# A change to a kernel

A Trainium2 kernel in raw Bass. Each change is traced through the code before it is run; then its result is given, and at the end why.

## The inputs

From the reference program:

~~~python
kernel_name = 'mk_conv_preact_d2_conv_nhwc128_db3f7d'
~~~

The reference program's inputs, by name, type and shape:

~~~text
x: float32 [64, 56, 56, 128]
L0_conv_qkv_w: float32 [128, 384]
L0_conv_qkv_b: float32 [384]
L0_conv_proj_w: float32 [128, 128]
L0_conv_proj_b: float32 [128]
L1_conv_qkv_w: float32 [128, 384]
L1_conv_qkv_b: float32 [384]
L1_conv_proj_w: float32 [128, 128]
L1_conv_proj_b: float32 [128]
L1_conv_bias_table: float32 [169, 4]
~~~

## The kernel

This version passes the check below. Parts that the changes do not touch are left out, as marked.

~~~python
from contextlib import ExitStack
import concourse.bass as bass
from concourse import mybir
F32 = mybir.dt.float32
ACT = mybir.ActivationFunctionType
ALU = mybir.AluOpType
AX = mybir.AxisListType
IMAGES, SIDE, CH = 64, 56, 128
WS, SHIFT, HEADS, GROUPS = 7, 3, 4, 32
HD = CH // HEADS
N = WS * WS
WPAD = 64
WINS = SIDE // WS
PAIRS = WINS // 2
STRIPS = SIDE // WS
TOK = WINS * N
PITCH = SIDE + SHIFT
ROWS_STRIP = WS * PITCH
IMG = PITCH * PITCH
RING = 3
TOTAL = IMAGES * STRIPS
LAG = 2 * STRIPS
LEAD = 2 * STRIPS
JT = 4
PT = TOK // JT
VW = HD + 1
GN_EPS = 1e-5
TABLE_SIDE = 2 * WS - 1
SCALE = {"A": float(CH) ** -0.5, "B": float(HD) ** -0.5}
STEPS = 2 * TOTAL
ALONE = LAG
HP_ORDER = (1, 0)
SCHEDULE = [(-2, 2, False), (2, ALONE - 2, True), (ALONE - 2, ALONE + 4, False),
# ... lines 34 to 40 left out
        self.n, self.stream, self.strip = n, stream, strip
        self.parity = parity
        self.part = part
# ... lines 44 to 58 left out
def walk(eng, body):
    for lo, hi, looped in SCHEDULE:
        if looped:
            with eng.Fori(0, (hi - lo) // 2) as it:
                for u in (lo, lo + 1):
                    body(*[later(step_at(u + k), it) for k in (-2, -1, 0, 1, 2)])
        else:
            for u in range(lo, hi):
                body(*[step_at(u + k) for k in (-2, -1, 0, 1, 2)])
def at_least(eng, sem, value):
    if not isinstance(value, int) or value > 0:
        eng.wait_ge(sem, value)
def when(eng, value, wanted, body):
    if isinstance(value, int):
        if value == wanted:
            body()
    else:
        with eng.If(value == wanted):
            body()
def ring_at(eng, strip):
    r = strip % (RING * STRIPS)
    gap = IMG - STRIPS * ROWS_STRIP
    if isinstance(strip, int):
        return r * ROWS_STRIP + (r // STRIPS) * gap
    r = eng.snap(r)
    return eng.snap(r * ROWS_STRIP + (r >> 3) * gap).with_bounds(min_val=0, max_val=RING * IMG - gap - ROWS_STRIP)
def rows(ring, off, col, width=SIDE, n=WS):
    v = ring[:, bass.ds(off + col, (n - 1) * PITCH + width)]
    return bass.AP(v.tensor, v.offset, [v.ap[0], [PITCH, n], [1, width]])
X_MEAN, X_VAR = 0, 1
X1_CHAN, X1_MEAN, X1_VAR = 0, 3, 5
def at_time(eng, step, phase, body):
    if step is None or not step.leads:
        return
    if isinstance(step.g, int):
        if STRIPS <= step.g < TOTAL + STRIPS:
            when(eng, step.g % STRIPS, phase, body)
    elif step.part == 1:
        when(eng, step.g & (STRIPS - 1), phase, body)
    else:
        when(eng, step.g, phase + (STRIPS if step.part == 0 else TOTAL), body)
def window_attention_layers(nc, x, qkv_w, qkv_b, proj_w, proj_b, bias_rev, mask, ident_in, group_in, out):
    with ExitStack() as ctx:
        ctx.enter_context(nc.allow_non_contiguous_dma("small loads of biases and the relative bias table"))
        def sb(name, shape):
            return ctx.enter_context(nc.sbuf_tensor(name, shape, F32))
        def sem(name):
            return ctx.enter_context(nc.semaphore(name))
        score_banks = ctx.enter_context(nc.psum_tensor("score_banks", [128, HEADS, 512], F32))
        q_bank, k_bank = [ctx.enter_context(nc.psum_tensor(f"{b}_bank", [128, 512], F32)) for b in ("q", "k")]
        o_banks = ctx.enter_context(nc.psum_tensor("o_banks", [128, 2, 512], F32))
        y_bank = k_bank
        v_bank, ot_bank = o_banks[:, 0, :], o_banks[:, 1, :]
        o_groups = o_banks[:, :, 0:HEADS * 2 * VW].rearrange("p b (g v) -> p b g v", v=VW)
        swap_bank = score_banks[:, 2, :]
        stat_col = swap_bank[:, 508:509]
        ident = sb("ident", [128, 128])
        group_avg = sb("group_avg", [128, 128])
        w_qkv = {s: sb(f"w_qkv_{s}", [CH, 3 * CH]) for s in "AB"}
        w_proj = {s: sb(f"w_proj_{s}", [CH, CH]) for s in "AB"}
        b_qkv = {s: sb(f"b_qkv_{s}", [CH, 3]) for s in "AB"}
        b_proj = {s: sb(f"b_proj_{s}", [CH, 1]) for s in "AB"}
        b_q_scaled = {s: sb(f"b_q_scaled_{s}", [CH, 1]) for s in "AB"}
        mask_tab = sb("mask_tab", [128, 2 * PAIRS * N])
        bias_tab = sb("bias_tab", [128, HEADS * N])
        minus_half = sb("minus_half", [128, 1])
        eps = sb("eps", [128, 1])
        idle_dve = sb("idle_dve", [128, 1])
        zero = sb("zero", [128, 1])
        xr = sb("xr", [128, RING * IMG])
        x1r = sb("x1r", [128, RING * IMG])
# ... lines 130 to 134 left out
        logits = sb("logits", [128, HEADS, PAIRS, N])
        neg_max = sb("neg_max", [128, HEADS, PAIRS])
# ... lines 137 to 144 left out
        bn = {s: sb(f"bn_{s}", [128, STRIPS * 6]) for s in "AB"}
        chan = {s: sb(f"chan_{s}", [128, 2]) for s in "AB"}
        gmean = {s: sb(f"gmean_{s}", [128, 1]) for s in "AB"}
        dev = {s: sb(f"dev_{s}", [128, 1]) for s in "AB"}
        dev2 = {s: sb(f"dev2_{s}", [128, 1]) for s in "AB"}
        spread = {s: sb(f"spread_{s}", [128, 1]) for s in "AB"}
        gvar = {s: sb(f"gvar_{s}", [128, 1]) for s in "AB"}
        grstd = {s: sb(f"grstd_{s}", [128, 1]) for s in "AB"}
        cur_mean = {s: sb(f"cur_mean_{s}", [128, 1]) for s in "AB"}
        cur_rstd = {s: sb(f"cur_rstd_{s}", [128, 1]) for s in "AB"}
# ... lines 155 to 159 left out
        x_swapped = sem("x_swapped")
# ... lines 161 to 167 left out
        scores_done = sem("scores_done")
        biased = sem("biased")
        max_done = sem("max_done")
        shifted = sem("shifted")
        exp_done = sem("exp_done")
# ... lines 173 to 178 left out
        x1_written = sem("x1_written")
        y_swapped, y_staged, y_stored = sem("y_swapped"), sem("y_staged"), sem("y_stored")
        bn_done = {s: sem(f"bn_done_{s}") for s in "AB"}
        chan_done = {s: sem(f"chan_done_{s}") for s in "AB"}
        gmean_mm = {s: sem(f"gmean_mm_{s}") for s in "AB"}
        gmean_out = {s: sem(f"gmean_out_{s}") for s in "AB"}
        spread_out = {s: sem(f"spread_out_{s}") for s in "AB"}
        gvar_mm = {s: sem(f"gvar_mm_{s}") for s in "AB"}
        gvar_out = {s: sem(f"gvar_out_{s}") for s in "AB"}
        pool_step = sem("pool_step")
        stats_cur = {s: sem(f"stats_cur_{s}") for s in "AB"}
        def stat_matmul(pe, s, image):
            at_least(pe, chan_done[s], image + 1)
            nc.tensor.matmul(stat_col, group_avg[:, :], chan[s][:, 0:1], start=True, stop=True)\
                .then_inc(gmean_mm[s], 1)
        def spread_matmul(pe, s, image):
            at_least(pe, spread_out[s], image + 1)
            nc.tensor.matmul(stat_col, group_avg[:, :], spread[s][:, :], start=True, stop=True)\
                .then_inc(gvar_mm[s], 1)
        def mean_copy(act, s, image):
            at_least(act, gmean_mm[s], image + 1)
            nc.scalar.copy(gmean[s][:, :], stat_col).then_inc(gmean_out[s], 1)
        def var_copy(act, s, image):
            at_least(act, gvar_mm[s], image + 1)
            nc.scalar.activation(gvar[s][:, :], stat_col, ACT.Identity, bias=eps[:, :]).then_inc(gvar_out[s], 1)
        def image_before(t):
            return (t >> 3) - 1
        def v_half(step, a):
            src = o_banks[a * WPAD:(a + 1) * WPAD, 0, :].rearrange("p (g h d) -> p g h d", g=4, h=HEADS)
            dst = v_bd[step.parity][a * WPAD:(a + 1) * WPAD].rearrange("p b w h a v -> p (b w) h a v")
            return dst[:, :, :, a, 0:HD], src
        def slot_of(c, parity=0):
            return c % 2 if isinstance(c, int) else parity
        block = ctx.enter_context(nc.Block())
        @block.sync
        def _(sp):
            def chunk(images, k):
                at = k * (TOK * CH)
                return bass.AP(images.tensor, at if isinstance(k, int) else sp.snap(at),
                               [[JT * CH, PT], [1, JT * CH]])
            def load(c, k, slot, swapped):
                src = chunk(x, k)
                if not isinstance(swapped, int):
                    swapped = sp.snap(swapped)
                at_least(sp, x_swapped, swapped)
                sp.dma_start(x_in[slot][:, :], src).then_inc(x_loaded[slot], 16)
            for slot in range(2):
                load(slot, slot, slot, 0)
            sp.dma_start(ident[:, :], ident_in).then_inc(consts_in, 16)
            sp.dma_start(group_avg[:, :], group_in).then_inc(consts_in, 16)
            for s in "AB":
                sp.dma_start(w_qkv[s][:, :], qkv_w[s]).then_inc(consts_in, 16)
                sp.dma_start(w_proj[s][:, :], proj_w[s]).then_inc(consts_in, 16)
                sp.dma_start(b_qkv[s][:, :], qkv_b[s].rearrange("(t p) -> p t", p=CH)).then_inc(consts_in, 16)
                sp.dma_start(b_proj[s][:, :], proj_b[s].rearrange("(p o) -> p o", o=1)).then_inc(consts_in, 16)
            sp.dma_start(mask_tab[:, :], mask).then_inc(consts_in, 16)
            def relative_bias(q):
                first = (WS - 1 - q // WS) * TABLE_SIDE + WS - 1 - q % WS
                src = bass.AP(bias_rev.tensor, bias_rev.offset + first,
                              [[TABLE_SIDE ** 2, 1], [TABLE_SIDE ** 2, HEADS], [TABLE_SIDE, WS], [1, WS]])
                dst = bias_tab[q:q + 1, :].rearrange("p (h a b) -> p h a b", h=HEADS, a=WS)
                sp.dma_start(dst, src).then_inc(bias_in, 16)
            for c in range(2, LEAD + 1):
                load(c, c, c % 2, c - 1)
                if c == 2:
                    sp.wait_ge(buffers_set, 1)
                for q in range((c - 2) * 4, min((c - 1) * 4, N)):
                    relative_bias(q)
            sp.wait_ge(bias_in, N * 16)
            sp.dma_start(bias_tab[WPAD:WPAD + N, :], bias_tab[0:N, :]).then_inc(bias_in, 16)
            def step(before, prev, cur, nxt, after):
                if cur is not None and cur.stream == "A":
                    c = cur.strip + LEAD + 1
                    if isinstance(c, int):
                        if c < TOTAL + LEAD:
                            paired = c < LAG + LEAD
                            load(c, c % TOTAL, c % 2 if paired else 0, c - 1 if paired else c)
                    elif cur.part == 0:
                        load(c, c, 1 - cur.parity, c - 1)
                    else:
                        load(c, c % TOTAL, 0, c)
                if before is not None and before.stream == "B":
                    m = before.strip
                    at_least(sp, y_staged, m + 1)
                    sp.dma_start(chunk(out, m), out_st[:, :]).then_inc(y_stored, 16)
            walk(sp, step)
            sp.wait_ge(y_stored, TOTAL * 16)
        @block.gpsimd
        def _(pool):
            nc.gpsimd.memset(zero[:, :], 0.0)
            nc.gpsimd.memset(minus_half[:, :], -0.5).then_inc(pool_step, 1)
            pool.wait_ge(pool_step, 1)
            def pad_image(ring, img, done, to_low):
                off = img % RING * IMG
                own = SHIFT if to_low else 0
                for r0, c0, n, width, dr, dc in ((own, 0, SIDE, SHIFT, 0, 1), (0, own, SHIFT, SIDE, 1, 0),
                                                 (0, 0, SHIFT, SHIFT, 1, 1)):
                    first = rows(ring, off + r0 * PITCH, c0, width, n)
                    second = rows(ring, off + (r0 + dr * SIDE) * PITCH, c0 + dc * SIDE, width, n)
                    dst, src = (first, second) if to_low else (second, first)
                    nc.gpsimd.tensor_copy(dst, src).then_inc(done, 1)
            def finish_stats(s, img, before):
                pool.wait_ge(gmean_out[s], img + 1)
                nc.gpsimd.tensor_tensor(dev[s][:, :], chan[s][:, 0:1], gmean[s][:, :], ALU.subtract)\
                    .then_inc(pool_step, 1)
                pool.wait_ge(pool_step, before + 1)
                nc.gpsimd.tensor_tensor(dev2[s][:, :], dev[s][:, :], dev[s][:, :], ALU.mult)\
                    .then_inc(pool_step, 1)
                pool.wait_ge(pool_step, before + 2)
                nc.gpsimd.tensor_tensor(spread[s][:, :], dev2[s][:, :], chan[s][:, 1:2], ALU.add)\
                    .then_inc(spread_out[s], 1)
                pool.wait_ge(gvar_out[s], img + 1)
                nc.gpsimd.tensor_tensor(grstd[s][:, :], gvar[s][:, :], minus_half[:, :], ALU.pow)\
                    .then_inc(pool_step, 1)
                pool.wait_ge(pool_step, before + 3)
            def publish(s, normed):
                for to, of in ((cur_mean[s], gmean[s]), (cur_rstd[s], grstd[s])):
                    at_least(pool, norm_done, normed)
                    nc.gpsimd.tensor_tensor(to[:, :], of[:, :], zero[:, :], ALU.add).then_inc(stats_cur[s], 1)
            pool.wait_ge(x_stored, STRIPS)
            pad_image(xr, 0, x_padded, False)
            finish_stats("A", 0, 1)
            publish("A", 0)
            pool.wait_ge(x_stored, 2 * STRIPS)
            pad_image(xr, 1, x_padded, False)
            def image(i, before, a_normed, b_normed):
                finish_stats("A", i + 1, before)
                if b_normed is not None:
                    pool.wait_ge(x1_written, i * STRIPS)
                    pad_image(x1r, i - 1, x1_padded, True)
                    finish_stats("B", i - 1, before + 3)
                publish("A", a_normed)
                if b_normed is not None:
                    publish("B", b_normed)
                pool.wait_ge(x_stored, (i + 3) * STRIPS)
                pad_image(xr, i + 2, x_padded, False)
            image(0, 4, STRIPS, None)
            image(1, 7, 2 * STRIPS, 0)
            with pool.Fori(2, IMAGES) as i:
                image(i, i * 6 + 1, i * 16 - 1, i * 16)
            pool.wait_ge(x1_written, TOTAL)
            pad_image(x1r, IMAGES - 1, x1_padded, True)
            finish_stats("B", IMAGES - 1, IMAGES * 6 + 1)
            publish("B", STEPS - STRIPS)
        @block.scalar
        def _(act):
            act.wait_ge(consts_in, 16 * 11)
            act.wait_ge(buffers_set, 2)
            act.wait_ge(banks_set, 1)
            def store_chunk(c, with_stats, step=None):
                def after_swap(copy, s, image):
                    at_least(act, x_swapped, c + 1)
                    copy(act, s, image)
                if step is not None:
                    at_time(act, step, X1_MEAN, lambda: after_swap(mean_copy, "B", image_before(step.g)))
                    at_time(act, step, X1_VAR, lambda: after_swap(var_copy, "B", image_before(step.g)))
                if with_stats:
                    when(act, c & 7, X_MEAN, lambda: after_swap(mean_copy, "A", image_before(c)))
                    when(act, c & 7, X_VAR, lambda: after_swap(var_copy, "A", image_before(c)))
                dst = rows(xr, ring_at(act, c), 0)
                dst = bass.AP(dst.tensor, dst.offset, [dst.ap[0], [PITCH, WS], [JT, SIDE // JT], [1, JT]])
                src = swap_bank[:, 0:TOK].rearrange("p (j r q) -> p r q j", j=JT, r=WS)
                at_least(act, x_swapped, c + 1)
                nc.scalar.copy(dst, src).then_inc(x_stored, 1)
            def exponentials(st, k):
                at_least(act, shifted, st.n * 2 + k + 1)
                heads = slice(2 * HP_ORDER[k], 2 * HP_ORDER[k] + 2)
                nc.scalar.activation(
                    probs[:, heads].rearrange("p h j k -> p (h j) k")[:, :, 0:N],
                    logits[:, heads].rearrange("p h j k -> p (h j) k"), ACT.Exp).then_inc(exp_done, 1)
            with act.Fori(0, STRIPS) as c:
                store_chunk(c, False)
            with act.Fori(STRIPS, LEAD) as c:
                store_chunk(c, True)
            def step(before, prev, cur, nxt, after):
                if nxt is not None:
                    s = nxt.stream
                    at_least(act, q_done, nxt.n + 1)
                    nc.scalar.activation(q_t[:, :], q_bank[:, 0:TOK], ACT.Identity,
                                         bias=b_q_scaled[s][:, :], scale=SCALE[s]).then_inc(q_copied, 1)
                    at_least(act, k_done, nxt.n + 1)
                    nc.scalar.activation(k_t[:, :], k_bank[:, 0:TOK], ACT.Identity,
                                         bias=b_qkv[s][:, 1:2]).then_inc(k_copied, 1)
                if cur is not None:
                    exponentials(cur, 1)
                if cur is not None and cur.stream == "A":
                    store_chunk(cur.strip + LEAD, True, cur)
                else:
                    at_time(act, cur, X1_MEAN, lambda: mean_copy(act, "B", image_before(cur.g)))
                    at_time(act, cur, X1_VAR, lambda: var_copy(act, "B", image_before(cur.g)))
                if before is not None and before.stream == "B":
                    m = before.strip
                    at_least(act, y_stored, m * 16)
                    at_least(act, y_swapped, m + 1)
                    nc.scalar.copy(out_st[:, :], score_banks[0:PT, 2, :]).then_inc(y_staged, 1)
                if nxt is not None:
                    at_least(act, v_done, nxt.n + 1)
                    nc.scalar.copy(*v_half(nxt, 0)).then_inc(v_copied0, 1)
                if prev is not None:
                    at_least(act, ot_done, prev.n + 1)
                    src = ot_bank.rearrange("p (w q) -> p w q", q=WPAD)[:, :, 0:N]\
                        .rearrange("p w (i j) -> p w i j", j=WS)
                    dst = o_t[:, :].rearrange("p (i w j) -> p w i j", w=WINS, j=WS)
                    nc.scalar.activation(dst, src, ACT.Identity, bias=b_qkv[prev.stream][:, 2:3])\
                        .then_inc(ot_copied, 1)
                if cur is not None:
                    for k, hp in enumerate(HP_ORDER):
                        at_least(act, pt_done, cur.n * 2 + k + 1)
                        src = score_banks[:, hp, :].rearrange("p (b q) -> p b q", q=WPAD)[:, :, 0:N]
                        dst = probs_t[:, hp].rearrange("p a b w q -> p (a b w) q")
                        nc.scalar.copy(dst, src).then_inc(pt_copied, 1)
                if nxt is not None:
                    exponentials(nxt, 0)
            walk(act, step)
        @block.vector
        def _(dve):
# ... lines 395 to 405 left out
            nc.vector.tensor_scalar(b_q_scaled["A"][:, :], b_qkv["A"][:, 0:1], SCALE["A"], None, ALU.mult)
            nc.vector.tensor_scalar(b_q_scaled["B"][:, :], b_qkv["B"][:, 0:1], SCALE["B"], None, ALU.mult)\
# ... lines 408 to 411 left out
            def chunk_stats(c):
                at_least(dve, x_stored, c + 1)
                nc.vector.bn_stats(bn["A"][:, bass.ds((c & 7) * 6, 6)], rows(xr, ring_at(dve, c), 0))\
                    .then_inc(bn_done["A"], 1)
            def channel_stats(s, count):
                at_least(dve, bn_done[s], count)
                nc.vector.memset(idle_dve[:, :], 0.0)
                nc.vector.bn_aggr(chan[s][:, :], bn[s][:, :]).then_inc(chan_done[s], 1)
            for first in (0, STRIPS):
                with dve.Fori(first, first + STRIPS) as c:
                    chunk_stats(c)
                if first == 0:
                    channel_stats("A", STRIPS)
            dve.wait_ge(stats_cur["A"], 2)
            channel_stats("A", 2 * STRIPS)
            def normalise(st):
                s, strip = st.stream, st.strip
                at_least(dve, v_done, st.n - 1)
                img = strip >> 3
                at_least(dve, stats_cur[s], img * 2 + 2)
                at_least(dve, x_padded if s == "A" else x1_padded, img * 3 + 3)
                off = ring_at(dve, strip)
                start = SHIFT * PITCH + SHIFT if s == "A" else 0
                v = rows(xr if s == "A" else x1r, off + start, 0)
                src = bass.AP(v.tensor, v.offset, [v.ap[0], [WS, WINS], [PITCH, WS], [1, WS]])
                dst = xn[st.parity][:, :].rearrange("p (w q) -> p w q", q=WPAD)[:, :, 0:N]\
                    .rearrange("p w (i j) -> p w i j", j=WS)
                nc.vector.tensor_scalar(dst, src, cur_mean[s][:, :], cur_rstd[s][:, :],
                                        ALU.subtract, ALU.mult).then_inc(norm_done, 1)
            def of_heads(hp):
                return slice(2 * hp, 2 * hp + 2)
            def in_bank(hp):
                return score_banks[:, of_heads(hp), 0:PAIRS * N]
            def add_table(st, k):
                hp = HP_ORDER[k]
                n = st.n * 2 + k + 1
                if st.stream == "A":
                    def mask_last():
                        table = mask_tab[:, PAIRS * N:2 * PAIRS * N]
                        table = bass.AP(table.tensor, table.offset, [table.ap[0], [0, 2], [1, PAIRS * N]])
                        at_least(dve, scores_done, n)
                        nc.vector.tensor_tensor(in_bank(hp), in_bank(hp), table, ALU.add).then_inc(biased, 1)
                    def mask_usual():
                        half, cols = slice(WPAD, WPAD + N), slice((PAIRS - 1) * N, PAIRS * N)
                        table = mask_tab[half, cols]
                        table = bass.AP(table.tensor, table.offset, [table.ap[0], [0, 2], [1, N]])
                        bank = score_banks[half, of_heads(hp), cols]
                        at_least(dve, scores_done, n)
                        nc.vector.tensor_tensor(bank, bank, table, ALU.add).then_inc(biased, 1)
                    last = (st.strip & 7) + 1 >> 3
                    when(dve, last, 1, mask_last)
                    when(dve, last, 0, mask_usual)
                else:
                    if k == 0:
                        at_least(dve, bias_in, (N + 1) * 16)
                    table = bias_tab[:, 2 * hp * N:(2 * hp + 2) * N]
                    table = bass.AP(table.tensor, table.offset, [table.ap[0], [N, 2], [0, PAIRS], [1, N]])
                    at_least(dve, scores_done, n)
                    nc.vector.tensor_tensor(logits[:, of_heads(hp)],
                                            in_bank(hp).rearrange("p h (j k) -> p h j k", k=N), table, ALU.add)\
                        .then_inc(biased, 1)
            def scores_of(st, k):
                hp = HP_ORDER[k]
                if st.stream == "A":
                    return in_bank(hp).rearrange("p h (j k) -> p h j k", k=N)
                return logits[:, of_heads(hp)]
            def row_max(st, k):
                n = st.n * 2 + k + 1
                at_least(dve, biased, n)
                nc.vector.tensor_reduce(neg_max[:, of_heads(HP_ORDER[k])], scores_of(st, k), AX.X, ALU.max,
                                        negate=True).then_inc(max_done, 1)
            def subtract_max(st, k):
                n = st.n * 2 + k + 1
                at_least(dve, max_done, n)
                top = neg_max[:, of_heads(HP_ORDER[k])]
                top = bass.AP(top.tensor, top.offset, [top.ap[0], [PAIRS, 2], [1, PAIRS], [0, N]])
                nc.vector.tensor_tensor(logits[:, of_heads(HP_ORDER[k])], scores_of(st, k), top, ALU.add)\
                    .then_inc(shifted, 1)
            def add_residual(st):
                s = st.stream
                off = ring_at(dve, st.strip)
                at_least(dve, y_done, st.n + 1)
                y = y_bank[:, 0:TOK].rearrange("p (i c) -> p i c", i=WS)
                if s == "A":
                    place = off + SHIFT * PITCH
                    nc.vector.scalar_tensor_tensor(
                        rows(x1r, place, SHIFT), y, b_proj[s][:, :], rows(xr, place, SHIFT),
                        ALU.add, ALU.add).then_inc(y_taken, 1)
                else:
                    nc.vector.scalar_tensor_tensor(
                        y_t[:, :].rearrange("p (i c) -> p i c", i=WS), y, b_proj[s][:, :],
                        rows(x1r, off, 0), ALU.add, ALU.add).then_inc(y_taken, 1)
# ... lines 504 to 511 left out
            def scale_outputs(st):
                at_least(dve, sums_safe, st.n + 1)
                nc.vector.reciprocal(inv_sums[:, :, :], sums[:, :, :]).then_inc(sums_inverted, 1)
                at_least(dve, sums_inverted, st.n + 1)
                inv = inv_sums[:, :, :]
                inv = bass.AP(inv.tensor, inv.offset, [inv.ap[0], [2 * HEADS, 2], [1, 2 * HEADS], [0, HD]])
                nc.vector.tensor_tensor(
                    o_sb[:, :, :].rearrange("p (b a) (h d) -> p b (a h) d", b=2, h=HEADS),
                    o_groups[:, :, :, 0:HD], inv, ALU.mult).then_inc(o_scaled, 1)
            def step(before, prev, cur, nxt, after):
                if nxt is not None:
                    at_least(dve, v_done, nxt.n + 1)
                    nc.vector.tensor_copy(*v_half(nxt, 1)).then_inc(v_copied1, 1)
                chunk = cur.strip + LEAD if cur is not None and cur.stream == "A" else None
                if nxt is not None:
                    add_table(nxt, 0)
                if after is not None:
                    normalise(after)
                if nxt is not None:
                    row_max(nxt, 0)
                if chunk is not None:
                    chunk_stats(chunk)
                if nxt is not None:
                    subtract_max(nxt, 0)
                if chunk is not None:
                    when(dve, chunk & 7, STRIPS - 1, lambda: channel_stats("A", chunk + 1))
                if prev is not None:
                    add_residual(prev)
                if cur is not None:
                    clamp_sums(cur)
                if prev is not None and prev.stream == "A":
                    x1_stats(prev)
                if cur is not None:
                    scale_outputs(cur)
                if nxt is not None:
                    add_table(nxt, 1)
                at_time(dve, cur, X1_CHAN, lambda: channel_stats_x1(cur))
                if nxt is not None:
                    row_max(nxt, 1)
                    subtract_max(nxt, 1)
            def channel_stats_x1(cur):
                at_least(dve, x1_written, (cur.g >> 3) * STRIPS)
                nc.vector.memset(idle_dve[:, :], 0.0)
                nc.vector.bn_aggr(chan["B"][:, :], bn["B"][:, :]).then_inc(chan_done["B"], 1)
            walk(dve, step)
        @block.tensor
        def _(pe):
            pe.wait_ge(consts_in, 16 * 11)
            pe.wait_ge(banks_set, 1)
            pe.wait_ge(buffers_set, 2)
            def swap_chunk(c, slot, loaded, with_stats):
                if with_stats:
                    when(pe, c & 7, X_MEAN, lambda: stat_matmul(pe, "A", image_before(c)))
                    when(pe, c & 7, X_VAR, lambda: spread_matmul(pe, "A", image_before(c)))
                at_least(pe, x_loaded[slot], loaded)
                for j in range(JT):
                    last = nc.tensor.transpose(swap_bank[:, j * PT:(j + 1) * PT],
                                               x_in[slot][:, j * CH:(j + 1) * CH], ident[0:PT, 0:PT])
                last.then_inc(x_swapped, 1)
            def first_chunks(half_c):
                for slot in range(2):
                    c = half_c * 2 + slot
                    at_least(pe, x_stored, c)
                    swap_chunk(c, slot, half_c * 16 + 16, not isinstance(c, int))
            first_chunks(0)
            with pe.Fori(1, LEAD // 2) as half_c:
                first_chunks(half_c)
            pe.wait_ge(x_stored, LEAD)
            def scores(hp):
                for win in range(WINS):
                    j, half = place(win)
                    for h in (2 * hp, 2 * hp + 1):
                        last = nc.tensor.matmul(
                            score_banks[half * WPAD:half * WPAD + N, h, j * N:(j + 1) * N],
                            q_t[h * HD:(h + 1) * HD, win * N:(win + 1) * N],
                            k_t[h * HD:(h + 1) * HD, win * N:(win + 1) * N], start=True, stop=True)
                last.then_inc(scores_done, 1)
            def step(before, prev, cur, nxt, after):
                if nxt is not None:
                    w, tokens = w_qkv[nxt.stream], xn[nxt.parity]
                    moving = tokens[:, :].rearrange("p (w q) -> p w q", q=WPAD)[:, :, 0:N]
                    at_least(pe, norm_done, nxt.n + 1)
                    at_least(pe, q_copied, nxt.n)
                    nc.tensor.matmul(q_bank[:, 0:TOK], w[:, 0:CH], moving, start=True, stop=True)\
                        .then_inc(q_done, 1)
                    at_least(pe, y_taken, nxt.n - 2)
                    nc.tensor.matmul(k_bank[:, 0:TOK], w[:, CH:2 * CH], moving, start=True, stop=True)\
                        .then_inc(k_done, 1)
                if cur is not None:
                    image = image_before(cur.g)
                    at_least(pe, shifted, cur.n * 2 + 1)
                    def mean_b():
                        stat_matmul(pe, "B", image)
                        if cur.stream == "B":
                            at_least(pe, gmean_out["B"], image + 1)
                    def var_b():
                        spread_matmul(pe, "B", image)
                        if cur.stream == "B":
                            at_least(pe, gvar_out["B"], image + 1)
                    at_time(pe, cur, X1_MEAN, mean_b)
                    at_time(pe, cur, X1_VAR, var_b)
                if cur is not None and cur.stream == "A":
                    c = cur.strip + LEAD
                    if cur.part == 0:
                        slot = cur.parity
                        loaded = ((c >> 1) + 1) * 16
                    else:
                        slot = 0
                        loaded = (c - (LAG + LEAD) // 2 + 1) * 16
                    swap_chunk(c, slot, loaded, True)
                if before is not None and before.stream == "B":
                    at_least(pe, y_taken, before.n + 1)
                    for j in range(JT):
# ... lines 625 to 662 left out
                    if before is not None and before.stream == "B":
                        at_least(pe, y_staged, before.strip + 1)
                    scores(HP_ORDER[0])
                if prev is not None:
                    at_least(pe, ot_copied, prev.n + 1)
                    nc.tensor.matmul(y_bank[:, 0:TOK], w_proj[prev.stream][:, :], o_t[:, :],
                                     start=True, stop=True).then_inc(y_done, 1)
# ... lines 670 to 687 left out
def kernel(x, L0_conv_qkv_w, L0_conv_qkv_b, L0_conv_proj_w, L0_conv_proj_b,
# ... lines 689 to 698 left out
    for last in range(2):
# ... lines 700 to 714 left out
    d = {k: nc.dram_tensor(f"in_{k}", v.shape, mybir.dt.from_np(v.dtype), kind="ExternalInput").ap()
         for k, v in feeds.items()}
    out = nc.dram_tensor("out", feeds["x"].shape, F32, kind="ExternalOutput").ap()
# ... lines 718 to 724 left out
~~~

## The check

Each version is built for the chip and then run in the instruction-level simulator with its race detector on. The run must end, and the outputs must be finite and agree with the reference within bounds. A version can fail by a data race, a semaphore race, a deadlock, NaN or inf, wrong values, a read of memory that it has not written, or a refusal by the build. The simulator fills memory that was never written with NaN and refuses most reads of bytes that still belong to an earlier tile.

## Change 1, to the kernel above

~~~diff
--- before.py
+++ after.py
@@ -85,18 +85,32 @@
 def rows(ring, off, col, width=SIDE, n=WS):
     v = ring[:, bass.ds(off + col, (n - 1) * PITCH + width)]
     return bass.AP(v.tensor, v.offset, [v.ap[0], [PITCH, n], [1, width]])
-X_MEAN, X_VAR = 0, 1
-X1_CHAN, X1_MEAN, X1_VAR = 0, 3, 5
-def at_time(eng, step, phase, body):
+CHAN, MEAN, VAR = 0, 1, 5
+def at_phase(eng, step, phases, body, first_x=0):
     if step is None or not step.leads:
         return
-    if isinstance(step.g, int):
-        if STRIPS <= step.g < TOTAL + STRIPS:
-            when(eng, step.g % STRIPS, phase, body)
+    g = step.g
+    x_image, x1_image = (g >> 3) + 1, (g >> 3) - 1
+    def both(phase):
+        body(phase, "A", x_image)
+        body(phase, "B", x1_image)
+    if isinstance(g, int):
+        if g % STRIPS in phases:
+            if first_x <= g < TOTAL:
+                body(g % STRIPS, "A", x_image)
+            if STRIPS <= g < TOTAL + STRIPS:
+                body(g % STRIPS, "B", x1_image)
+    elif step.part == 1 and len(phases) == 1:
+        when(eng, g & (STRIPS - 1), phases[0], lambda: both(phases[0]))
     elif step.part == 1:
-        when(eng, step.g & (STRIPS - 1), phase, body)
+        when(eng, g & 3, MEAN & 3, lambda: [when(eng, g & (STRIPS - 1), p, lambda: both(p)) for p in phases])
     else:
-        when(eng, step.g, phase + (STRIPS if step.part == 0 else TOTAL), body)
+        for p in phases:
+            if step.part == 0:
+                when(eng, g, p, lambda: body(p, "A", x_image))
+                when(eng, g, p + STRIPS, lambda: both(p))
+            else:
+                when(eng, g, p + TOTAL, lambda: body(p, "B", x1_image))
 def window_attention_layers(nc, x, qkv_w, qkv_b, proj_w, proj_b, bias_rev, mask, ident_in, group_in, out):
     with ExitStack() as ctx:
         ctx.enter_context(nc.allow_non_contiguous_dma("small loads of biases and the relative bias table"))
@@ -111,7 +125,7 @@
         v_bank, ot_bank = o_banks[:, 0, :], o_banks[:, 1, :]
         o_groups = o_banks[:, :, 0:HEADS * 2 * VW].rearrange("p b (g v) -> p b g v", v=VW)
         swap_bank = score_banks[:, 2, :]
-        stat_col = swap_bank[:, 508:509]
+        stat_col = {"A": q_bank[:, 508:509], "B": q_bank[:, 509:510]}
         ident = sb("ident", [128, 128])
         group_avg = sb("group_avg", [128, 128])
         w_qkv = {s: sb(f"w_qkv_{s}", [CH, 3 * CH]) for s in "AB"}
@@ -123,7 +137,8 @@
         bias_tab = sb("bias_tab", [128, HEADS * N])
         minus_half = sb("minus_half", [128, 1])
         eps = sb("eps", [128, 1])
-        idle_dve = sb("idle_dve", [128, 1])
+        idle_dve = {s: sb(f"idle_dve_{s}", [128, 1]) for s in "AB"}
+        idle_after = {s: sb(f"idle_after_{s}", [128, 1]) for s in "AB"}
         zero = sb("zero", [128, 1])
         xr = sb("xr", [128, RING * IMG])
         x1r = sb("x1r", [128, RING * IMG])
@@ -189,20 +204,22 @@
         stats_cur = {s: sem(f"stats_cur_{s}") for s in "AB"}
         def stat_matmul(pe, s, image):
             at_least(pe, chan_done[s], image + 1)
-            nc.tensor.matmul(stat_col, group_avg[:, :], chan[s][:, 0:1], start=True, stop=True)\
+            nc.tensor.matmul(stat_col[s], group_avg[:, :], chan[s][:, 0:1], start=True, stop=True)\
                 .then_inc(gmean_mm[s], 1)
         def spread_matmul(pe, s, image):
             at_least(pe, spread_out[s], image + 1)
-            nc.tensor.matmul(stat_col, group_avg[:, :], spread[s][:, :], start=True, stop=True)\
+            nc.tensor.matmul(stat_col[s], group_avg[:, :], spread[s][:, :], start=True, stop=True)\
                 .then_inc(gvar_mm[s], 1)
         def mean_copy(act, s, image):
             at_least(act, gmean_mm[s], image + 1)
-            nc.scalar.copy(gmean[s][:, :], stat_col).then_inc(gmean_out[s], 1)
+            nc.scalar.copy(gmean[s][:, :], stat_col[s]).then_inc(gmean_out[s], 1)
         def var_copy(act, s, image):
             at_least(act, gvar_mm[s], image + 1)
-            nc.scalar.activation(gvar[s][:, :], stat_col, ACT.Identity, bias=eps[:, :]).then_inc(gvar_out[s], 1)
-        def image_before(t):
-            return (t >> 3) - 1
+            nc.scalar.activation(gvar[s][:, :], stat_col[s], ACT.Identity, bias=eps[:, :]).then_inc(gvar_out[s], 1)
+        def stat_copy(act):
+            return lambda phase, s, image: (mean_copy if phase == MEAN else var_copy)(act, s, image)
+        def stat_product(pe):
+            return lambda phase, s, image: (stat_matmul if phase == MEAN else spread_matmul)(pe, s, image)
         def v_half(step, a):
             src = o_banks[a * WPAD:(a + 1) * WPAD, 0, :].rearrange("p (g h d) -> p g h d", g=4, h=HEADS)
             dst = v_bd[step.parity][a * WPAD:(a + 1) * WPAD].rearrange("p b w h a v -> p (b w) h a v")
@@ -277,7 +294,7 @@
                     second = rows(ring, off + (r0 + dr * SIDE) * PITCH, c0 + dc * SIDE, width, n)
                     dst, src = (first, second) if to_low else (second, first)
                     nc.gpsimd.tensor_copy(dst, src).then_inc(done, 1)
-            def finish_stats(s, img, before):
+            def spread_of(s, img, before):
                 pool.wait_ge(gmean_out[s], img + 1)
                 nc.gpsimd.tensor_tensor(dev[s][:, :], chan[s][:, 0:1], gmean[s][:, :], ALU.subtract)\
                     .then_inc(pool_step, 1)
@@ -287,26 +304,33 @@
                 pool.wait_ge(pool_step, before + 2)
                 nc.gpsimd.tensor_tensor(spread[s][:, :], dev2[s][:, :], chan[s][:, 1:2], ALU.add)\
                     .then_inc(spread_out[s], 1)
+            def invert(s, img, before):
                 pool.wait_ge(gvar_out[s], img + 1)
                 nc.gpsimd.tensor_tensor(grstd[s][:, :], gvar[s][:, :], minus_half[:, :], ALU.pow)\
                     .then_inc(pool_step, 1)
-                pool.wait_ge(pool_step, before + 3)
+                pool.wait_ge(pool_step, before + 1)
             def publish(s, normed):
                 for to, of in ((cur_mean[s], gmean[s]), (cur_rstd[s], grstd[s])):
                     at_least(pool, norm_done, normed)
                     nc.gpsimd.tensor_tensor(to[:, :], of[:, :], zero[:, :], ALU.add).then_inc(stats_cur[s], 1)
             pool.wait_ge(x_stored, STRIPS)
             pad_image(xr, 0, x_padded, False)
-            finish_stats("A", 0, 1)
+            spread_of("A", 0, 1)
+            invert("A", 0, 3)
             publish("A", 0)
             pool.wait_ge(x_stored, 2 * STRIPS)
             pad_image(xr, 1, x_padded, False)
             def image(i, before, a_normed, b_normed):
-                finish_stats("A", i + 1, before)
-                if b_normed is not None:
+                if b_normed is None:
+                    spread_of("A", i + 1, before)
+                    invert("A", i + 1, before + 2)
+                else:
                     pool.wait_ge(x1_written, i * STRIPS)
                     pad_image(x1r, i - 1, x1_padded, True)
-                    finish_stats("B", i - 1, before + 3)
+                    spread_of("A", i + 1, before)
+                    spread_of("B", i - 1, before + 2)
+                    invert("A", i + 1, before + 4)
+                    invert("B", i - 1, before + 5)
                 publish("A", a_normed)
                 if b_normed is not None:
                     publish("B", b_normed)
@@ -318,25 +342,18 @@
                 image(i, i * 6 + 1, i * 16 - 1, i * 16)
             pool.wait_ge(x1_written, TOTAL)
             pad_image(x1r, IMAGES - 1, x1_padded, True)
-            finish_stats("B", IMAGES - 1, IMAGES * 6 + 1)
+            spread_of("B", IMAGES - 1, IMAGES * 6 + 1)
+            invert("B", IMAGES - 1, IMAGES * 6 + 3)
             publish("B", STEPS - STRIPS)
         @block.scalar
         def _(act):
             act.wait_ge(consts_in, 16 * 11)
             act.wait_ge(buffers_set, 2)
             act.wait_ge(banks_set, 1)
-            def store_chunk(c, with_stats, step=None):
-                def after_swap(copy, s, image):
-                    at_least(act, x_swapped, c + 1)
-                    copy(act, s, image)
-                if step is not None:
-                    at_time(act, step, X1_MEAN, lambda: after_swap(mean_copy, "B", image_before(step.g)))
-                    at_time(act, step, X1_VAR, lambda: after_swap(var_copy, "B", image_before(step.g)))
-                if with_stats:
-                    when(act, c & 7, X_MEAN, lambda: after_swap(mean_copy, "A", image_before(c)))
-                    when(act, c & 7, X_VAR, lambda: after_swap(var_copy, "A", image_before(c)))
+            def place_of(c):
                 dst = rows(xr, ring_at(act, c), 0)
-                dst = bass.AP(dst.tensor, dst.offset, [dst.ap[0], [PITCH, WS], [JT, SIDE // JT], [1, JT]])
+                return bass.AP(dst.tensor, dst.offset, [dst.ap[0], [PITCH, WS], [JT, SIDE // JT], [1, JT]])
+            def store_chunk(c, dst):
                 src = swap_bank[:, 0:TOK].rearrange("p (j r q) -> p r q j", j=JT, r=WS)
                 at_least(act, x_swapped, c + 1)
                 nc.scalar.copy(dst, src).then_inc(x_stored, 1)
@@ -347,10 +364,14 @@
                     probs[:, heads].rearrange("p h j k -> p (h j) k")[:, :, 0:N],
                     logits[:, heads].rearrange("p h j k -> p (h j) k"), ACT.Exp).then_inc(exp_done, 1)
             with act.Fori(0, STRIPS) as c:
-                store_chunk(c, False)
+                store_chunk(c, place_of(c))
             with act.Fori(STRIPS, LEAD) as c:
-                store_chunk(c, True)
+                when(act, c, STRIPS + MEAN, lambda: mean_copy(act, "A", 0))
+                when(act, c, STRIPS + VAR, lambda: var_copy(act, "A", 0))
+                store_chunk(c, place_of(c))
             def step(before, prev, cur, nxt, after):
+                if cur is not None and cur.stream == "A":
+                    chunk_place = place_of(cur.strip + LEAD)
                 if nxt is not None:
                     s = nxt.stream
                     at_least(act, q_done, nxt.n + 1)
@@ -362,10 +383,7 @@
                 if cur is not None:
                     exponentials(cur, 1)
                 if cur is not None and cur.stream == "A":
-                    store_chunk(cur.strip + LEAD, True, cur)
-                else:
-                    at_time(act, cur, X1_MEAN, lambda: mean_copy(act, "B", image_before(cur.g)))
-                    at_time(act, cur, X1_VAR, lambda: var_copy(act, "B", image_before(cur.g)))
+                    store_chunk(cur.strip + LEAD, chunk_place)
                 if before is not None and before.stream == "B":
                     m = before.strip
                     at_least(act, y_stored, m * 16)
@@ -387,6 +405,7 @@
                         src = score_banks[:, hp, :].rearrange("p (b q) -> p b q", q=WPAD)[:, :, 0:N]
                         dst = probs_t[:, hp].rearrange("p a b w q -> p (a b w) q")
                         nc.scalar.copy(dst, src).then_inc(pt_copied, 1)
+                at_phase(act, cur, (MEAN, VAR), stat_copy(act))
                 if nxt is not None:
                     exponentials(nxt, 0)
             walk(act, step)
@@ -413,17 +432,19 @@
                 at_least(dve, x_stored, c + 1)
                 nc.vector.bn_stats(bn["A"][:, bass.ds((c & 7) * 6, 6)], rows(xr, ring_at(dve, c), 0))\
                     .then_inc(bn_done["A"], 1)
-            def channel_stats(s, count):
-                at_least(dve, bn_done[s], count)
-                nc.vector.memset(idle_dve[:, :], 0.0)
+            def channel_stats(s, count, done):
+                at_least(dve, bn_done[s] if s == "A" else x1_written, count)
+                nc.vector.memset(idle_dve[s][:, :], 0.0)
                 nc.vector.bn_aggr(chan[s][:, :], bn[s][:, :]).then_inc(chan_done[s], 1)
+                at_least(dve, chan_done[s], done)
+                nc.vector.memset(idle_after[s][:, :], 0.0)
             for first in (0, STRIPS):
                 with dve.Fori(first, first + STRIPS) as c:
                     chunk_stats(c)
                 if first == 0:
-                    channel_stats("A", STRIPS)
+                    channel_stats("A", STRIPS, 1)
             dve.wait_ge(stats_cur["A"], 2)
-            channel_stats("A", 2 * STRIPS)
+            channel_stats("A", 2 * STRIPS, 2)
             def normalise(st):
                 s, strip = st.stream, st.strip
                 at_least(dve, v_done, st.n - 1)
@@ -446,21 +467,12 @@
                 hp = HP_ORDER[k]
                 n = st.n * 2 + k + 1
                 if st.stream == "A":
-                    def mask_last():
-                        table = mask_tab[:, PAIRS * N:2 * PAIRS * N]
-                        table = bass.AP(table.tensor, table.offset, [table.ap[0], [0, 2], [1, PAIRS * N]])
-                        at_least(dve, scores_done, n)
-                        nc.vector.tensor_tensor(in_bank(hp), in_bank(hp), table, ALU.add).then_inc(biased, 1)
-                    def mask_usual():
-                        half, cols = slice(WPAD, WPAD + N), slice((PAIRS - 1) * N, PAIRS * N)
-                        table = mask_tab[half, cols]
-                        table = bass.AP(table.tensor, table.offset, [table.ap[0], [0, 2], [1, N]])
-                        bank = score_banks[half, of_heads(hp), cols]
-                        at_least(dve, scores_done, n)
-                        nc.vector.tensor_tensor(bank, bank, table, ALU.add).then_inc(biased, 1)
                     last = (st.strip & 7) + 1 >> 3
-                    when(dve, last, 1, mask_last)
-                    when(dve, last, 0, mask_usual)
+                    table = mask_tab[:, bass.ds(last * (PAIRS * N), PAIRS * N)]
+                    table = bass.AP(table.tensor, table.offset, [table.ap[0], [0, 2], [1, PAIRS * N]])
+                    at_least(dve, scores_done, n)
+                    nc.vector.tensor_tensor(logits[:, of_heads(hp)].rearrange("p h j k -> p h (j k)"),
+                                            in_bank(hp), table, ALU.add).then_inc(biased, 1)
                 else:
                     if k == 0:
                         at_least(dve, bias_in, (N + 1) * 16)
@@ -470,22 +482,17 @@
                     nc.vector.tensor_tensor(logits[:, of_heads(hp)],
                                             in_bank(hp).rearrange("p h (j k) -> p h j k", k=N), table, ALU.add)\
                         .then_inc(biased, 1)
-            def scores_of(st, k):
-                hp = HP_ORDER[k]
-                if st.stream == "A":
-                    return in_bank(hp).rearrange("p h (j k) -> p h j k", k=N)
-                return logits[:, of_heads(hp)]
             def row_max(st, k):
                 n = st.n * 2 + k + 1
                 at_least(dve, biased, n)
-                nc.vector.tensor_reduce(neg_max[:, of_heads(HP_ORDER[k])], scores_of(st, k), AX.X, ALU.max,
+                nc.vector.tensor_reduce(neg_max[:, of_heads(HP_ORDER[k])], logits[:, of_heads(HP_ORDER[k])], AX.X, ALU.max,
                                         negate=True).then_inc(max_done, 1)
             def subtract_max(st, k):
                 n = st.n * 2 + k + 1
                 at_least(dve, max_done, n)
                 top = neg_max[:, of_heads(HP_ORDER[k])]
                 top = bass.AP(top.tensor, top.offset, [top.ap[0], [PAIRS, 2], [1, PAIRS], [0, N]])
-                nc.vector.tensor_tensor(logits[:, of_heads(HP_ORDER[k])], scores_of(st, k), top, ALU.add)\
+                nc.vector.tensor_tensor(logits[:, of_heads(HP_ORDER[k])], logits[:, of_heads(HP_ORDER[k])], top, ALU.add)\
                     .then_inc(shifted, 1)
             def add_residual(st):
                 s = st.stream
@@ -529,12 +536,8 @@
                     normalise(after)
                 if nxt is not None:
                     row_max(nxt, 0)
-                if chunk is not None:
-                    chunk_stats(chunk)
                 if nxt is not None:
                     subtract_max(nxt, 0)
-                if chunk is not None:
-                    when(dve, chunk & 7, STRIPS - 1, lambda: channel_stats("A", chunk + 1))
                 if prev is not None:
                     add_residual(prev)
                 if cur is not None:
@@ -545,24 +548,20 @@
                     scale_outputs(cur)
                 if nxt is not None:
                     add_table(nxt, 1)
-                at_time(dve, cur, X1_CHAN, lambda: channel_stats_x1(cur))
+                at_phase(dve, cur, (CHAN,), lambda phase, s, image: channel_stats(
+                    s, (image + 1) * STRIPS, image + 1), first_x=STRIPS)
+                if chunk is not None:
+                    chunk_stats(chunk)
                 if nxt is not None:
                     row_max(nxt, 1)
                     subtract_max(nxt, 1)
-            def channel_stats_x1(cur):
-                at_least(dve, x1_written, (cur.g >> 3) * STRIPS)
-                nc.vector.memset(idle_dve[:, :], 0.0)
-                nc.vector.bn_aggr(chan["B"][:, :], bn["B"][:, :]).then_inc(chan_done["B"], 1)
             walk(dve, step)
         @block.tensor
         def _(pe):
             pe.wait_ge(consts_in, 16 * 11)
             pe.wait_ge(banks_set, 1)
             pe.wait_ge(buffers_set, 2)
-            def swap_chunk(c, slot, loaded, with_stats):
-                if with_stats:
-                    when(pe, c & 7, X_MEAN, lambda: stat_matmul(pe, "A", image_before(c)))
-                    when(pe, c & 7, X_VAR, lambda: spread_matmul(pe, "A", image_before(c)))
+            def swap_chunk(c, slot, loaded):
                 at_least(pe, x_loaded[slot], loaded)
                 for j in range(JT):
                     last = nc.tensor.transpose(swap_bank[:, j * PT:(j + 1) * PT],
@@ -572,7 +571,10 @@
                 for slot in range(2):
                     c = half_c * 2 + slot
                     at_least(pe, x_stored, c)
-                    swap_chunk(c, slot, half_c * 16 + 16, not isinstance(c, int))
+                    if not isinstance(c, int):
+                        when(pe, c, STRIPS + MEAN, lambda: stat_matmul(pe, "A", 0))
+                        when(pe, c, STRIPS + VAR, lambda: spread_matmul(pe, "A", 0))
+                    swap_chunk(c, slot, half_c * 16 + 16)
             first_chunks(0)
             with pe.Fori(1, LEAD // 2) as half_c:
                 first_chunks(half_c)
@@ -592,24 +594,15 @@
                     moving = tokens[:, :].rearrange("p (w q) -> p w q", q=WPAD)[:, :, 0:N]
                     at_least(pe, norm_done, nxt.n + 1)
                     at_least(pe, q_copied, nxt.n)
+                    if cur is not None:
+                        at_least(pe, exp_done, cur.n * 2 + 1)
                     nc.tensor.matmul(q_bank[:, 0:TOK], w[:, 0:CH], moving, start=True, stop=True)\
                         .then_inc(q_done, 1)
                     at_least(pe, y_taken, nxt.n - 2)
                     nc.tensor.matmul(k_bank[:, 0:TOK], w[:, CH:2 * CH], moving, start=True, stop=True)\
                         .then_inc(k_done, 1)
                 if cur is not None:
-                    image = image_before(cur.g)
                     at_least(pe, shifted, cur.n * 2 + 1)
-                    def mean_b():
-                        stat_matmul(pe, "B", image)
-                        if cur.stream == "B":
-                            at_least(pe, gmean_out["B"], image + 1)
-                    def var_b():
-                        spread_matmul(pe, "B", image)
-                        if cur.stream == "B":
-                            at_least(pe, gvar_out["B"], image + 1)
-                    at_time(pe, cur, X1_MEAN, mean_b)
-                    at_time(pe, cur, X1_VAR, var_b)
                 if cur is not None and cur.stream == "A":
                     c = cur.strip + LEAD
                     if cur.part == 0:
@@ -618,7 +611,7 @@
                     else:
                         slot = 0
                         loaded = (c - (LAG + LEAD) // 2 + 1) * 16
-                    swap_chunk(c, slot, loaded, True)
+                    swap_chunk(c, slot, loaded)
                 if before is not None and before.stream == "B":
                     at_least(pe, y_taken, before.n + 1)
                     for j in range(JT):
@@ -663,6 +656,7 @@
                     if before is not None and before.stream == "B":
                         at_least(pe, y_staged, before.strip + 1)
                     scores(HP_ORDER[0])
+                at_phase(pe, cur, (MEAN, VAR), stat_product(pe))
                 if prev is not None:
                     at_least(pe, ot_copied, prev.n + 1)
                     nc.tensor.matmul(y_bank[:, 0:TOK], w_proj[prev.stream][:, :], o_t[:, :],
~~~

### Trace

1. Hunks in order.
 - `at_time` becomes `at_phase`, with CHAN 0, MEAN 1, VAR 5. One step can now serve stream A (image (g>>3)+1) and stream B (image (g>>3)-1).
 - `stat_col` moves from score bank 2 to `q_bank` columns 508 (A) and 509 (B).
 - `idle_dve` is split per stream and `idle_after` is added.
 - The stat helpers index `stat_col[s]`, and `image_before` goes.
 - Pool: `finish_stats` becomes `spread_of` plus `invert`, interleaved for A and B.
 - ACT: `after_swap` goes, stat copies move after the `pt_done` copies, and `place_of` is computed early.
 - DVE: `channel_stats` gains a self wait, A's mask add writes `logits`, and `chunk_stats` moves late.
 - PE: prologue stats sit at c = 9 and 13, an `exp_done` wait precedes the q matmul, the B-only `gmean_out`/`gvar_out` waits go, and stat products follow `scores(HP_ORDER[0])`.

2. Do the `pool_step` counts hold? The memset gives 1. `spread_of("A", 0, 1)` gives 2 and 3, and `invert("A", 0, 3)` waits for 4. Image 0 ends at 7. Image 1 runs A 8, 9, B 10, 11, inverts 12, 13. Image 2 has before = 2*6+1 = 13. Image 63 ends at 385 = IMAGES*6+1, where the closing B work begins. All counts match.

3. Are the images right? The prologue handles A image 0 and issues `channel_stats("A", 16, 2)`. At g=1, x_image is 1, so PE waits chan_done A >= 2, which the prologue supplies. At g=8, A needs count 24: chunks through g=7 are 0..23, and the moved `chunk_stats` runs after the aggregate, so slot 0 is not yet replaced. At g=504, A image 64 needs 520 chunks, 0..519, which exist because loads continue to TOTAL+LEAD; Pool consumes A image 64 in image(63). B at g=8 waits x1_written >= 8. In the part 0 loop (cur 2..13), the tests g == 5, 8, 9, 13 are exact. The body of `leads` is left out; A leading the pairs fits the counts 16i-1 and 16i.

4. Is there a deadlock between phases 1 and 5? `spread_of` A now sits behind `pool.wait_ge(x1_written, i * STRIPS)`. For i=1 that is 8, reached by the step at g=8; the PE product at g=9 needs only chan_done. ACT then copies both means, Pool spreads both, and PE at g=13 waits spread_out. Pool's previous image needs x_stored >= 24, chunk 23, stored at g=7. No cycle appears in the printed lines.

5. Can `chan`, `gmean` or `gvar` be overwritten early? DVE rewrites chan A at g=8m, having begun to normalise A image m, which waited `stats_cur["A"]` >= 2m+2, posted after Pool's reads of image m's stats. For B, the first strip of image m-2 is normalised one step before the leading A step g=8m. ACT's mean overwrite at g=8m+1 follows q and k work on those strips, hence their publishes. These orders hold.

6. The mask change. `bass.ds(last * (PAIRS * N), PAIRS * N)` has last 0 or 1, inside the 2*PAIRS*N columns; one PSUM input, one SBUF input and an fp32 SBUF output are legal on VectorE. Could the early write to `logits` of nxt meet ACT's exponential of cur? The add waits scores_done, and PE's q matmul waited exp_done >= cur.n*2+1, which covers k=0. For k=1 stream B already writes `logits` at this place after the same wait, but the PE lines that order it are left out. The first half of the mask table is loaded whole; its values come from lines left out.

7. Same-engine reads on DVE: A's aggregate waits `bn_done["A"]`, and B's waits `x1_written`, as the removed function did. Row max waits `biased`, subtraction waits `max_done`. The new `at_least(dve, chan_done[s], done)` is met by DVE's own increment. Three extra four-byte columns are negligible.

8. `q_bank` across steps. The q matmul writes columns 0:392 and the stat products 508 and 509, all in one bank on all four quadrants. Products in step u come after the scores, which consume `q_t` and so need ACT's q copy; that exact wait is left out. The next q matmul waits exp_done >= cur.n*2+1, posted by `exponentials(nxt, 0)`, which follows the stat copies in ACT's strict FIFO. Prologue: the var copy at c=13 precedes x_stored 14, and PE waits LEAD = 16. The bank is guarded across steps.

9. `q_bank` within one step. At g=9, PE runs `both(1)`: `stat_matmul` A into column 508, incrementing `gmean_mm["A"]`, then waits only `chan_done["B"]` and writes column 509. ACT runs `mean_copy` A after `at_least(act, gmean_mm[s], image + 1)`, which the first matmul alone meets. Does anything place B's matmul before that read? `gmean_mm["B"]` is waited on only after A's copy. The disjoint columns do not help: per the Trainium skill's PSUM page, a TensorE write and a ScalarE read in one bank and quadrant at once collide whatever the columns. The removed lines guarded reads of this kind in the old bank: `after_swap` waited x_swapped c+1 before reading column 508 of `swap_bank`, and B phases made PE wait gmean_out where `cur.stream == "B"`.

10. Could another wait cover step 9? ACT first waits `pt_done` >= cur.n*2+2. If the second set of transposes is issued after the stat products, PE's in-order completion makes the pair safe. Those transposes lie in the left-out lines, either before `scores(HP_ORDER[0])` or after the y matmul. The printed lines do not settle which. Phase 5 has the same shape: `gvar_mm["A"]` releases a read of column 508 while `spread_matmul` B writes 509. It recurs for nearly every image.

11. Weighing. Counts, images, reuse and progress closed. The one exposed pair is ACT's read of `q_bank` column 508 beside PE's write of column 509, first at g=9, with no printed wait between them and two former guards of stat reads removed. Only an unseen placement of the `pt_done` transposes could order it. The forecast is a PSUM bank race, with real room for a pass.

Verdict before the run: it fails with a data race (chance of passing: 45 in 100).

### Result

The version failed with a data race.

~~~text
PsumBankConflict: PSUM bank conflict (core 0): Activation READ(q_bank) and the earlier PE WRITE(q_bank) both use PSUM bank 4, partitions 0-31, and nothing orders them: the earlier instruction is PE instruction #780 and engine Activation is only synchronized with PE instructions through #779.
Prior Instruction I-3057 :  PE Matmult wait:S[chan_done_B]>=R[PE_tmp_3050] out=[dt.float32@q_bank_set+509:[[512, 128], [1, 1]]] in=[dt.float32@chan_B_set:[[2, 128], [1, 1]], dt.float32@group_avg_set:[[128, 128], [1, 128]]] start_tensor_calc=True stop_tensor_calc=True tile_size=(128, 128) tile_position=(0, 0)  update:S[gmean_mm_B]++1
Current Instruction I-741 : ACT TensorCopy wait:S[gmean_mm_A]>=R[Activation_tmp_738] out=[dt.float32@gmean_A_set:[[1, 128], [1, 1]]] in=[dt.float32@q_bank_set+508:[[512, 128], [1, 1]]]  update:S[gmean_out_A]++1
~~~

## Trying a fix

Step 9 found this fault, and its phase 5 twin is in step 10. PE instruction #780 is B's product into column 509; ACT's read of column 508 waits only `gmean_mm_A`, hence #779. Each A copy has to wait also for B's product of the same phase, count `image - 1`.

~~~diff
--- before.py
+++ after.py
@@ -213,7 +213,11 @@
         def mean_copy(act, s, image):
             at_least(act, gmean_mm[s], image + 1)
+            if s == "A":
+                at_least(act, gmean_mm["B"], image - 1)
             nc.scalar.copy(gmean[s][:, :], stat_col[s]).then_inc(gmean_out[s], 1)
         def var_copy(act, s, image):
             at_least(act, gvar_mm[s], image + 1)
+            if s == "A":
+                at_least(act, gvar_mm["B"], image - 1)
             nc.scalar.activation(gvar[s][:, :], stat_col[s], ACT.Identity, bias=eps[:, :]).then_inc(gvar_out[s], 1)
         def stat_copy(act):
~~~

A at g=9 is image 2, so the new wait asks for one B product, that of image 0. Before g=8 the count is zero or less. PE's B product needs `chan_done` or `spread_out` from earlier work, never the A copy being held, so no cycle forms. The risks are a register-held wait for zero in part 0 and a second fault hidden by the first. The counts and the existing `exp_done` guard favour a pass. Chance of passing: 80 in 100.

The patched version passed the check.

The pass confirms that ordering A's copies behind B's products removes the race, though the patched version was not run on a chip. The patch cures the fault and gives up the overlap of ACT's A copy with PE's B product. A PE wait on `gmean_out["A"]` or `gvar_out["A"]` before B's product would be another place, untested. The VAR wait was not tested alone, so its need is not proven by a run.

## Why change 1 failed

The deciding rule is in the Trainium skill's PSUM page: a TensorE write and a ScalarE read in one bank and quadrant at the same time collide even at disjoint columns. On a chip an overlap raises `PSUM_COLLISION` and can give the reader wrong data, so the hazard is real there. The original kernel kept A's mean copy behind `at_least(act, x_swapped, c + 1)`, after the stat product and the transposes.

The trace in hindsight. The forecast was right, and for the reported cause. Step 9 decided it, and it holds. Step 10 left open whether `pt_done` transposes follow the products; the result settles that no such wait orders ACT with B's product. The `pool_step` totals recount: 7 after image 0, 13 after image 1, 385 after image 63. Steps 3, 5, 6 and 8 leaned partly on left-out lines (`leads`, the step pairing, the PE order, the `q_t` wait); the patched version shares them. Step 10's twin at VAR is likely the same fault but is not named by the message; the wait on `gvar_mm["B"]` orders it as well.

To carry over. When two matmul results are packed into one PSUM bank with separate semaphores, check that each read by another engine is ordered against every write to that bank and quadrant, not only against the write of its own column. Either the read waits for the other write, or the other write waits for the read. Disjoint columns give no protection.
